# A change to a kernel

A Trainium2 kernel in raw Bass. Each change is traced through the code before it is run; then its result is given, and at the end why.

## The inputs

From the reference program:

~~~python
kernel_name = 'mk_perceiver_d2_seqx_r2_98d705'
~~~

The reference program's inputs, by name, type and shape:

~~~text
x: float32 [4, 128, 512]
ctx_1024: float32 [4, 2048, 512]
mask_1x1xSxS2_bk0: bool [1, 1, 128, 2048]
L0_xattn_Wq: float32 [512, 512]
L0_xattn_bq: float32 [512]
L0_xattn_Wk: float32 [512, 512]
L0_xattn_bk: float32 [512]
L0_xattn_Wv: float32 [512, 512]
L0_xattn_bv: float32 [512]
L0_xattn_Wo: float32 [512, 512]
L0_xattn_bo: float32 [512]
L0_attn_w_attn: float32 [512, 2056]
L0_attn_w_proj: float32 [1024, 512]
L0_attn_ln_w: float32 [64]
L0_ffn_rw1: float32 [512, 2048]
L0_ffn_rb1: float32 [2048]
L0_ffn_rw2: float32 [2048, 8]
L0_ffn_rb2: float32 [8]
L0_ffn_w1: float32 [8, 512, 2048]
L0_ffn_b1: float32 [8, 2048]
L0_ffn_w2: float32 [8, 2048, 512]
L0_ffn_b2: float32 [8, 512]
L1_xattn_Wq: float32 [512, 512]
L1_xattn_bq: float32 [512]
L1_xattn_Wk: float32 [512, 512]
L1_xattn_bk: float32 [512]
L1_xattn_Wv: float32 [512, 512]
L1_xattn_bv: float32 [512]
L1_xattn_Wo: float32 [512, 512]
L1_xattn_bo: float32 [512]
L1_xattn_gamma: float32 [512]
L1_xattn_beta: float32 [512]
L1_attn_ln_w: float32 [512]
L1_attn_ln_b: float32 [512]
L1_attn_tmk: float32 [512]
L1_attn_tmv: float32 [512]
L1_attn_tmr: float32 [512]
L1_attn_decay_w: float32 [512]
L1_attn_Wk: float32 [512, 512]
L1_attn_Wv: float32 [512, 512]
L1_attn_Wr: float32 [512, 512]
L1_attn_Wo: float32 [512, 512]
L1_ffn_router_w: float32 [512, 8]
L1_ffn_router_b: float32 [8]
L1_ffn_we_gate: float32 [8, 512, 512]
L1_ffn_we_up: float32 [8, 512, 512]
L1_ffn_we_down: float32 [8, 512, 512]
~~~

## The kernel

This version passes the check below. Parts that the changes do not touch are left out, as marked.

~~~python
from contextlib import ExitStack
import numpy as np
import concourse.bass as bass
from concourse import mybir
from concourse.alu_op_type import AluOpType as ALU
ACT = mybir.ActivationFunctionType
AX = mybir.AxisListType
F32 = mybir.dt.float32
F32R = mybir.dt.float32r
U8 = mybir.dt.uint8
U32 = mybir.dt.uint32
P = 128
D = 512
C = D // P
NB = 4
# ... lines 16 to 18 left out
HD = D // HEADS
# ... lines 20 to 23 left out
NE = 8
# ... lines 25 to 27 left out
class Mem:
    def __init__(self, nc, ctx, stage, spent):
        self.nc, self.ctx, self.stage = nc, ctx, stage
        self.sems = []
        ctx.callback(lambda: spent.extend(self.sems))
    def sb(self, name, shape, dt=F32):
        return self.ctx.enter_context(self.nc.sbuf_tensor(f"{self.stage}_{name}", shape, dt))
# ... lines 35 to 42 left out
    def __init__(self, engine, sem, turn=0, per_turn=0):
        self.engine, self.sem, self.base, self.n = engine, sem, turn * per_turn, 0
    def then(self, ins):
        self.mark(ins)
        self.engine.wait_ge(self.sem, self.base + self.n)
# ... lines 48 to 52 left out
def f32(ap):
    return ap.bitcast(F32)
def three_products(pe, out, w_hi, w_lo, m_hi, m_lo, start, stop, check=True):
    pe.matmul(out, w_hi, m_hi, start=start, stop=False, skip_group_check=not check)
    pe.matmul(out, w_hi, m_lo, start=False, stop=False, skip_group_check=not check)
    return pe.matmul(out, w_lo, m_hi, start=False, stop=stop, skip_group_check=not check)
def keep_busy(pe, k, bank, n):
    for _ in range(2 * n):
        pe.matmul(bank[:, 0:2 * P], k["warm"][:, 0:P], k["warm"][:], start=True, stop=True)
# ... lines 62 to 79 left out
def finish_rows(nc, dve, k, squared, n, twice=False):
# ... lines 81 to 109 left out
def after(engine, sem, n):
    if n > 0:
        engine.wait_ge(sem, n)
def stage_cross(nc, k, name, t, L, x, x_in, mask, norm, prefetch):
# ... lines 114 to 121 left out
    LAG = 2
# ... lines 123 to 127 left out
    with ExitStack() as ctx:
# ... lines 129 to 163 left out
        var_done, std_done, xn_done, x_turned, xT_done = (sem(s) for s in ("var", "std", "xn_done", "x_turned", "xT_done"))
# ... lines 165 to 170 left out
        a_turned, aT_done, out_made, out_read = (sem(s) for s in ("a_turned", "aT_done", "out_made", "out_read"))
        done, acc_scaled, early_scaled, early_joined, late_joined = (sem(s) for s in ("done", "acc_scaled", "early_scaled", "early_joined", "late_joined"))
        ps = k["ps"]
        S, TB, OB, KV = ps[0:4], ps[4:6], ps[6], ps[7]
        QB = (S[2], OB, TB[1], TB[0])
        YB = (KV, KV, KV, S[3])
        HALF = C * D // 2
# ... lines 178 to 184 left out
        if norm:
            gamma_row, beta_row = spare[:, 2, :], spare[:, 3, :]
            y = (spare[:, 0, :], spare[:, 1, :], spare[:, 3, :], pr[:, 0, 0, :])
            yvar, ystd, summed, squared = (sem(s) for s in ("yvar", "ystd", "summed", "squared"))
        with nc.Block() as block:
            @block.sync
            def _(sp):
                if x_in is not None:
                    for i in range(2):
                        part_of = slice(i * HALF, (i + 1) * HALF)
# ... lines 195 to 227 left out
            def _(pool):
                clear_spent(nc, k["spent"])
                def low_part(g, c):
                    pool.wait_ge(chi_done, C * g + c + 1)
                    nc.gpsimd.tensor_tensor(clo[g % 2][:, c, :], raw[:, c, :], f32(chi[g % 2][:, c, :]), ALU.subtract) \
                        .then_inc(clo_done, 1)
# ... lines 234 to 278 left out
            def _(pe):
# ... lines 280 to 294 left out
                def project_v(g, n):
# ... lines 296 to 302 left out
                    to = TB[at] if at < LAG else KV
# ... lines 304 to 323 left out
                def scores(u):
# ... lines 325 to 330 left out
                    for i, (q_part, k_part) in enumerate(((qhi, khi), (qhi, klo), (qlo, khi))):
                        for h in range(HPT):
                            rows = slice(h * HD, (h + 1) * HD)
# ... lines 334 to 454 left out
            def _(dve):
# ... lines 456 to 488 left out
                    nc.vector.tensor_scalar(manyr, k["ones"][:], many[:, 0:1], None, ALU.mult).then_inc(any_done, 1)
# ... lines 490 to 524 left out
                def keep_output(u):
# ... lines 526 to 532 left out
                    to = acc[:, b % 2, :] if i == 0 else part[:, i % 2, :]
# ... lines 534 to 545 left out
                def fold_max(g):
# ... lines 547 to 550 left out
                    new, here = low_run[:, i % 2, :], nmax[:, b % 2, i, :]
# ... lines 552 to 837 left out
        S = {}
# ... lines 839 to 844 left out
        ps, ps2 = k["ps"], k["ps2"]
# ... lines 846 to 1271 left out
def stage_experts(nc, k, name, t, x, x_out, xg, od, layer, prefetch, second):
    HT = HID // P if layer == 0 else C
    GR = HT // C
    MORE = (2 * TOK - 1) // P
    NT = NE + MORE
    NG = NT * GR
    RW = 7 if layer == 0 else 6
    PAIRS = 5
    EARLY_LANDED = 0 if layer == 0 else 2
# ... lines 1281 to 1286 stand in the diff
        stream = [(0, 0), (0, 1)]
        for g in range(2, NG):
# ... lines 1289 to 1297 left out
    place = {block: n for n, block in enumerate(stream)}
    ps_of = k["ps"]
    with ExitStack() as ctx:
# ... lines 1301 to 1311 left out
        whi = [k["home"][0]] + [m.sb(f"whi{i + 1}", [P, n, C * D], F32R) for i, n in enumerate(sizes)]
        wlo = [k["home"][1]] + [m.sb(f"wlo{i + 1}", [P, n, C * D], F32R) for i, n in enumerate(sizes)]
        def part_of(tiles, kind, g):
            if first:
                return tiles[kind][:, g % 2, :]
            at = place[kind, g] % PAIRS
            return tiles[at // 2][:, at % 2, :]
# ... lines 1319 to 1325 stand in the diff
            return (hhi if c < 2 else hlo)[:, c % 2, :]
        ob = m.sb("ob", [P, 2, D])
        mv, ve = k["mv"], k["ve"][:, 0, :]
        std, rstd = m.sb("std", [P, NB]), m.sb("rstd", [P, NB])
        if first:
            rw1 = big[:].rearrange("p (g c h) -> p g c h", g=GR, c=C)
# ... lines 1332 to 1334 left out
            router = [tile[:].rearrange("p (c h) -> p c h", c=C) for tile in k["land"]] + [rw1[:, g] for g in range(2, GR)]
            b1, b1_more = m.sb("b1", [P, NE * HT]), m.sb("b1_more", [P, MORE, HT])
            b2, weT = m.sb("b2", [NE, D]), xn[0:NE, 3, :]
            we2, we = m.sb("we2", [P, NB, 2, NE]), m.sb("we", [P, NB, NE])
        else:
            raw = own_places
        RT = HT if first else C
# ... lines 1342 to 1358 stand in the diff
        prob = m.sb("prob", [P, NB, 2])
        number, first_slot, more_slot = m.sb("number", [P, NE]), m.sb("first_slot", [P, NE]), m.sb("more_slot", [P, NE])
        full, tile_no = m.sb("full", [P, NE, 3]), m.sb("tile_no", [P, MORE, NE])
        before = m.sb("before", [P, P])
        chosen, taken, seen = m.sb("chosen", [P, NB, 2, NE]), m.sb("taken", [P, NB, NE]), m.sb("seen", [P, NB + 1, NE])
# ... lines 1364 to 1367 left out
        slot_of, slot_f, slot_i = m.sb("slot_of", [P, NB, 2, NE]), m.sb("slot_f", [P, NB, 2]), m.sb("slot_i", [P, NB * 2], U32)
        owner, owner_f, owner_i = m.sb("owner", [P, MORE, NE]), m.sb("owner_f", [P, MORE]), m.sb("owner_i", [P, MORE], U32)
# ... lines 1370 to 1376 stand in the diff
        hi_done, lo_done = [m.sem(f"hi{i}") for i in range(KINDS)], [m.sem(f"lo{i}") for i in range(KINDS)]
        x_turned, xhi_done, xlo_done = m.sem("x_turned"), m.sem("xhi"), m.sem("xlo")
        hid_made, up_made, kept, h_turned, silu_done = (m.sem(n) for n in ("hid", "up", "kept", "h_turned", "silu"))
        hhi_done, hlo_done, out_made, out_kept = (m.sem(n) for n in ("hhi", "hlo", "out_made", "out_kept"))
# ... lines 1381 to 1392 stand in the diff
                owners = {}
                def load(n):
                    kind, g = stream[n]
                    if n >= RW:
                        old_kind, old_g = stream[n - RW]
                        sp.wait_ge(lo_done[old_kind], old_g + 1)
                    i, r = g // GR, g % GR
                    src = t[names[kind]][i * GR + r] if i < NE else \
# ... lines 1401 to 1445 left out
                for i, src in enumerate(prefetch):
                    place_n = max(n for n in range(len(stream)) if n % RW == own - 2 + i)
                    kind, g = stream[place_n]
# ... lines 1449 to 1478 left out
                    nc.gpsimd.tensor_tensor(xn_lo[:, b, :], xn[:, b, :], f32(xn_hi[:, b, :]), ALU.subtract).then_inc(s_["xn_lo"], 1)
# ... lines 1480 to 1491 left out
            def _(pe):
# ... lines 1493 to 1511 left out
                def to_logits(rows, g, n):
                    if first:
                        pe.wait_ge(s_["h_read"], C * (g + 1))
                    for q in range(C):
                        if not first and q < 2:
                            pe.wait_ge(s_["xT"], q + 1)
                        elif not first:
                            pe.wait_ge(s_["xT_late"], q - 1)
# ... lines 1520 to 1540 left out
                keep_busy(pe, k, ps[4], 12 if first else 8)
                pe.wait_ge(s_["cut"], 9)
                pe.wait_ge(s_["taken"], 1)
# ... lines 1544 to 1569 stand in the diff
                    for b in range(NB):
                        last = pe.transpose(ps[7][0:NE, b * P:(b + 1) * P], we[:, b, :], k["ident"][:])
                    last.then_inc(s_["we_turned"], 1)
# ... lines 1573 to 1577 left out
                def join_late(l):
                    pe.wait_ge(out_kept, EARLY + l + 1)
                    if l == 0:
                        pe.wait_ge(s_["late_kept"], LATE)
                        pe.wait_ge(xlo_done, NT)
                        if first:
                            pe.wait_ge(s_["b_in"], 32)
                            pe.wait_ge(s_["weT"], 1)
                    for b in range(NB):
# ... lines 1587 to 1590 left out
                        if l == LATE - 1:
                            last.then_inc(s_["y_made"], 1)
                def turn_x(i):
                    for c, (a, b) in enumerate(CHUNK):
                        if i == a:
                            pe.wait_ge(xg_in[c], 16)
                    after(pe, xlo_done, i)
                    for c in range(C):
                        last = pe.transpose(XB[:, c * P:(c + 1) * P], rows_in[:, i - 1, c * P:(c + 1) * P], k["ident"][:])
# ... lines 1600 to 1618 stand in the diff
                    if first:
                        after(pe, silu_done, g - 1)
                    else:
                        after(pe, hlo_done, g)
                    to = TB[g % 2] if first else TB[0]
                    for r in range(C):
                        last = pe.transpose(to[:, r * P:(r + 1) * P], hc[:, g % 2, r * P:(r + 1) * P], k["ident"][:])
# ... lines 1626 to 1645 stand in the diff
                            after(pe, kept, g - 1)
                            expand(HB[g % 2], 0, g).then_inc(hid_made, 1)
                        if 1 <= g <= NG:
# ... lines 1649 to 1652 left out
                        if g % GR == 2 and g // GR + 1 < NT:
# ... lines 1654 to 1658 left out
                        if g == GR - 1:
                            turn_weights()
                else:
                    for g in range(NG + 1):
                        if g == 1:
                            turn_h(0)
                        if g < NG:
                            after(pe, silu_done, g)
# ... lines 1667 to 1681 stand in the diff
                            join_late(0)
                        if g >= 1:
                            contract(g - 1)
                join_late(LATE - 1)
                def first_values():
                    pe.wait_ge(k["ahead"]["lo"], 2)
# ... lines 1688 to 1695 left out
            def _(act):
                def high(kind, g):
# ... lines 1698 to 1704 left out
                    elif n >= PAIRS:
                        old_kind, old_g = stream[n - PAIRS]
                        act.wait_ge((hid_made, up_made, out_made)[old_kind], old_g + 1)
                    elif n == PAIRS - 1:
                        act.wait_ge(x_turned, 2)
                    nc.scalar.copy(part_of(whi, kind, g), raw[n % RW]).then_inc(hi_done[kind], 1)
                def high_x(i):
                    act.wait_ge(x_turned, i + 1)
                    if first:
# ... lines 1714 to 1720 stand in the diff
                    act.wait_ge(x_turned, 1 if first else 2)
                    nc.scalar.copy(late_T[:, l, :], LB[l][:]).then_inc(s_["late_kept"], 1)
                def store(i):
# ... lines 1724 to 1726 left out
                def high_rows():
                    for b in range(NB):
                        act.wait_ge(s_["xn"], b + 1)
                        nc.scalar.copy(xn_hi[:, b, :], xn[:, b, :]).then_inc(s_["xn_hi"], 1)
                def high_router(g):
# ... lines 1732 to 1736 left out
                    nc.scalar.copy(whi[1][:, g % 2, :].rearrange("p (c h) -> p c h", c=C), router[g]).then_inc(rhi_done, 1)
                if first:
                    high_router(0)
                    for c in range(C):
                        act.wait_ge(s_["turned"], c + 1)
                        nc.scalar.copy(xT_hi(c), ps[c][:]).then_inc(s_["xThi"], 1)
# ... lines 1743 to 1754 left out
                else:
                    high_rows()
                    for c in (2, 3):
                        act.wait_ge(s_["turned"], c + 1)
                        nc.scalar.copy(xT[:, c, :], ps[c][:]).then_inc(s_["xT_late"], 1)
# ... lines 1760 to 1767 left out
                def late_distances():
                    act.wait_ge(s_["low_slots"], 1)
                    for b in range(NB):
                        for i, to in enumerate((late_of, late_2nd)):
                            nc.scalar.activation(to[:, :, b * P:(b + 1) * P], in_late[:], ACT.Abs, bias=low_slot[:, b, i:i + 1]) \
                                .then_inc(s_["late_apart"], 1)
                def late_shares():
                    act.wait_ge(s_["late_apart"], 2 * NB)
                    act.wait_ge(s_["low_prob"], 1)
                    for b in range(NB):
                        for i, to in enumerate((late_of, late_2nd)):
                            nc.scalar.activation(to[:, :, b * P:(b + 1) * P], to[:, :, b * P:(b + 1) * P], ACT.Relu,
# ... lines 1780 to 1785 stand in the diff
                    for g in range(NG + 2):
                        if g < NG:
                            act.wait_ge(hid_made, g + 1)
                            after(act, h_turned, g - 1)
                            nc.scalar.copy(hc[:, g % 2, :], HB[g % 2][:]).then_inc(kept, 1)
                        if 1 <= g <= NG:
# ... lines 1792 to 1794 left out
                            if j == NE * GR:
                                act.wait_ge(s_["b1_more"], 16 * MORE)
# ... lines 1797 to 1814 left out
                    for n, i in enumerate((1, 0)):
                        act.wait_ge(hid_made, NG - 1 + n)
                        act.wait_ge(k["landed"][i], 16 * ahead_landings[i])
                        nc.scalar.copy(k["home"][0][:, n, :], k["land"][i][:]).then_inc(k["ahead"]["hi"], 1)
# ... lines 1819 to 1822 left out
                else:
                    for g in range(NG + 1):
# ... lines 1825 to 1828 left out
                        if g >= 1:
                            act.wait_ge(h_turned, g)
                            after(act, out_made, g - 2)
# ... lines 1832 to 1842 stand in the diff
                            high(2, g)
                        if g >= 1:
                            act.wait_ge(out_made, g)
                            after(act, od_done[(g - 1) % 2], 16 * ((g - 1) // 2))
# ... lines 1847 to 1853 stand in the diff
            def _(dve):
                s = Steps(dve, s_["dstep"])
                dve.wait_ge(s_["std"], 1)
                s.then(nc.vector.reciprocal(rstd[:], std[:]))
                for b in range(NB):
                    nc.vector.tensor_scalar(xn[:, b, :], x[:, b, :], mv[:, b, 0:1], rstd[:, b:b + 1],
                                            ALU.subtract, ALU.mult).then_inc(s_["xn"], 1)
# ... lines 1861 to 1867 left out
                for c in range(C):
                    if first:
                        dve.wait_ge(s_["xThi"], c + 1)
                        nc.vector.tensor_tensor(xT_lo(c), ps[c][:], f32(xT_hi(c)), ALU.subtract).then_inc(s_["xT"], 1)
# ... lines 1872 to 1874 left out
                def low(kind, g):
                    n = place[kind, g]
                    dve.wait_ge(hi_done[kind], g + 1)
                    nc.vector.tensor_tensor(part_of(wlo, kind, g), raw[n % RW], f32(part_of(whi, kind, g)), ALU.subtract).then_inc(lo_done[kind], 1)
# ... lines 1879 to 1897 left out
                nc.vector.tensor_tensor(gap[:], best[:, :, 1], best[:, :, 0], ALU.subtract).then_inc(s_["gap"], 1)
# ... lines 1899 to 1901 left out
                s.then(nc.vector.tensor_tensor(chosen[:], number[:].unsqueeze(1).unsqueeze(1).to_broadcast([P, NB, 2, NE]),
                                               bidf[:, :, 0:2].unsqueeze(3).to_broadcast([P, NB, 2, NE]), ALU.is_equal))
                nc.vector.tensor_tensor(taken[:], chosen[:, :, 0, :], chosen[:, :, 1, :], ALU.add).then_inc(s_["taken"], 1)
                dve.wait_ge(s_["taken"], 1)
                s.mark(nc.vector.tensor_copy(seen[:, 1, :], taken[:, 0, :]))
                s.mark(nc.vector.tensor_tensor(pair[:], taken[:, 2, :], taken[:, 3, :], ALU.add))
                s.then(nc.vector.tensor_tensor(seen[:, 2, :], taken[:, 0, :], taken[:, 1, :], ALU.add))
# ... lines 1909 to 1922 stand in the diff
                s.then(nc.vector.tensor_tensor_scan(extra_end[:], k["ones"][:, 0:NE], extra[:], 0.0, ALU.mult, ALU.add))
                s.then(nc.vector.tensor_tensor(extra_at[:], extra_end[:], extra[:], ALU.subtract))
                s.then(nc.vector.scalar_tensor_tensor(out=jump[:], in0=extra_at[:], scalar=float(P), in1=more_slot[:],
                                                      op0=ALU.mult, op1=ALU.add))
                s.then(nc.vector.scalar_tensor_tensor(out=slot2[:], in0=rank[:], scalar=float(P),
# ... lines 1928 to 1933 left out
                def find_owners():
                    s.then(nc.vector.tensor_tensor(owner[:], extra_end[:].unsqueeze(1).to_broadcast([P, MORE, NE]), tile_no[:], ALU.is_le))
                    s.then(nc.vector.tensor_reduce(owner_f[:], owner[:], AX.X, ALU.add))
                    nc.vector.tensor_scalar(owner_i[:], owner_f[:], float(NE - 1), None, ALU.min).then_inc(s_["owners"], 1)
                def probabilities():
                    dve.wait_ge(s_["e2"], 1)
                    s.then(nc.vector.tensor_scalar_add(e1[:], e2[:], 1.0))
                    s.then(nc.vector.reciprocal(prob[:, :, 0], e1[:]))
                    s.then(nc.vector.tensor_tensor(prob[:, :, 1], e2[:], prob[:, :, 0], ALU.mult))
                    if not first:
                        nc.vector.tensor_scalar(low_prob[:], prob[:], -1.0, None, ALU.mult).then_inc(s_["low_prob"], 1)
                def low_part(kind, c):
                    at = slice(c * D, (c + 1) * D)
                    n = place[kind, 0]
                    dve.wait_ge(hi_done[kind], 1)
                    nc.vector.tensor_tensor(part_of(wlo, kind, 0)[:, at], raw[n % RW][:, at], f32(part_of(whi, kind, 0)[:, at]), ALU.subtract) \
                        .then_inc(lo_part if c < C - 1 else lo_done[kind], 1)
                def low_first_x():
                    dve.wait_ge(x_turned, 1)
                    nc.vector.tensor_copy(xTlo[:, 0, :], XLO[0][:]).then_inc(xlo_done, 1)
                def weigh_pairs():
                    if first:
                        s.then(nc.vector.tensor_tensor(we2[:], chosen[:], prob[:].unsqueeze(3).to_broadcast([P, NB, 2, NE]), ALU.mult))
                        nc.vector.tensor_tensor(we[:], we2[:, :, 0, :], we2[:, :, 1, :], ALU.add).then_inc(s_["we"], 1)
                    s.then(nc.vector.tensor_scalar(kept_f[:], slot_f[:], float(EARLY * P), None, ALU.is_lt))
                    s.mark(nc.vector.tensor_tensor(kept_prob[:], kept_f[:], prob[:], ALU.mult))
                    s.then(nc.vector.tensor_tensor(back_f[:], kept_f[:], slot_f[:], ALU.mult))
                    nc.vector.tensor_copy(back_i[:], back_f[:].rearrange("p b k -> p (b k)")).then_inc(s_["probs"], 1)
                def keep_weights():
                    if first:
                        dve.wait_ge(s_["we_turned"], 1)
                        dve.wait_ge(s_["scattered"], 16 * 2 * NB)
# ... lines 1966 to 1974 stand in the diff
                    last.then_inc(xlo_done, 1)
                def keep_out(i):
                    dve.wait_ge(out_made, GR * (i + 1))
                    after(dve, od_done[i % 2], 16 * (i // 2))
                    nc.vector.tensor_copy(ob[:, i % 2, :], OB[i % 2][:]).then_inc(out_kept, 1)
                def low_ahead():
                    for n, i in enumerate((1, 0)):
                        dve.wait_ge(hid_made, NG - 1 + n)
                        dve.wait_ge(k["ahead"]["hi"], n + 1)
                        nc.vector.tensor_tensor(k["home"][1][:, n, :], k["land"][i][:], f32(k["home"][0][:, n, :]), ALU.subtract) \
                            .then_inc(k["ahead"]["lo"], 1)
# ... lines 1986 to 1996 left out
                def add_late():
                    if not first:
                        dve.wait_ge(s_["late_near"], 2 * NB)
                    for l in range(LATE):
                        nc.vector.tensor_tensor(late_of[:, l, :], late_of[:, l, :], late_2nd[:, l, :], ALU.add).then_inc(s_["late_made"], 1)
                if first:
                    probabilities()
                    low_first_x()
                    late_by_comparison()
                    add_late()
                    find_owners()
                    weigh_pairs()
# ... lines 2009 to 2023 stand in the diff
                            keep_weights()
                        if 1 <= g <= NG:
                            j = g - 1
                            dve.wait_ge(silu_done, j + 1)
                            after(dve, out_made, j - 1)
                            nc.vector.tensor_copy(hhi[:, j % 2, :], act_h[:, j % 2, :]).then_inc(hhi_done, 1)
                            dve.wait_ge(hhi_done, j + 1)
                            nc.vector.tensor_tensor(hlo[:, j % 2, :], act_h[:, j % 2, :], f32(hhi[:, j % 2, :]), ALU.subtract) \
                                .then_inc(hlo_done, 1)
# ... lines 2033 to 2042 left out
                        if g >= 2 and (g - 2) % GR == GR - 1:
                            keep_out((g - 2) // GR)
                else:
                    for g in range(NG + 1):
                        if g >= 1:
# ... lines 2048 to 2070 stand in the diff
                    if not first:
                        add_back(b)
                    dve.wait_ge(s_["y_made"], b + 1)
# ... lines 2074 to 2079 left out
def stage_rwkv(nc, k, t, x, x_out, prefetch):
    KINDS = 3
    with ExitStack() as ctx:
# ... lines 2083 to 2087 left out
        hi, lo = ([m.sb(f"{n}{i}", [P, C, NB, P], F32R) for i in range(KINDS)] for n in ("hi", "lo"))
# ... lines 2089 to 2091 left out
        whi, wlo = ([tile[:, i, :].rearrange("p (c n) -> p c n", c=C) for i in range(2)]
                    + [m.sb(f"{n}{i}", [P, C, D], F32R)[:] for i in range(2, KINDS + 1)] for n, tile in zip(("whi", "wlo"), k["home"]))
# ... lines 2094 to 2103 left out
        s_ = {n: m.sem(n) for n in ("c_in", "dstep", "std", "zn", "turned", "zT", "decay", "rise", "blend", "hi", "lo",
                                    "whi", "wlo", "v_made", "vT", "k_made", "kv", "state", "shi", "slo", "r_made", "r", "o_made",
                                    "rate", "done", "stored", "grown", "xz", "summed", "squared")}
        w_in = [m.sem(f"w_in{i}") for i in range(KINDS + 1)]
        ps = k["ps"]
# ... lines 2109 to 2224 left out
                    nc.vector.tensor_tensor(wlo[i][:], raw[i % 2], f32(whi[i][:]), ALU.subtract).then_inc(s_["wlo"], 1)
# ... lines 2226 to 2232 left out
                    nc.vector.tensor_tensor(lo[i][:, c], blend[:, c % 2], f32(hi[i][:, c]), ALU.subtract).then_inc(s_["lo"], 1)
# ... lines 2234 to 2280 left out
def build(nc, t, out, stages=99):
    def dram(name, shape, dt=F32):
        return nc.dram_tensor(name, shape, dt, kind="Internal").ap()
    slots = (NE + (2 * TOK - 1) // P) * P
    xg, od = dram("slot_rows", (slots, D)), dram("slot_outputs", (slots, D))
    with ExitStack() as ctx:
        k = {
            "ident": ctx.enter_context(nc.sbuf_tensor("ident", [P, P], F32)),
            "ones": ctx.enter_context(nc.sbuf_tensor("ones", [P, P], F32)),
            "warm": ctx.enter_context(nc.sbuf_tensor("warm", [P, 2 * P], F32R)),
            "stats": ctx.enter_context(nc.sbuf_tensor("row_stats", [P, NB, 6], F32)),
            "mv": ctx.enter_context(nc.sbuf_tensor("row_mv", [P, NB, 2], F32)),
            "ve": ctx.enter_context(nc.sbuf_tensor("row_ve", [P, 2, NB], F32)),
            "low_mean": ctx.enter_context(nc.sbuf_tensor("low_mean", [P, NB], F32)),
            "row_var": ctx.enter_context(nc.sbuf_tensor("row_var", [P, NB], F32)),
            "home": [ctx.enter_context(nc.sbuf_tensor(n, [P, 2, C * D], F32R)) for n in ("home_hi", "home_lo")],
            "land": [ctx.enter_context(nc.sbuf_tensor(f"land{i}", [P, C * D], F32)) for i in range(2)],
            "landed": [nc.alloc_semaphore(f"landed{i}") for i in range(2)],
            "landings": [0, 0],
            "ahead": {n: nc.alloc_semaphore(f"ahead_{n}") for n in ("hi", "lo", "v")},
            "spent": [],
# ... lines 2302 to 2310 stand in the diff
            nxt = (t["L1_attn_Wv"],) if layer == 1 else (t["L0_attn_w_attn"][:, :, 0:D], t["L0_attn_w_attn"][:, :, D:2 * D])
            stage_cross(nc, k, f"c{layer}", t, f"L{layer}_xattn_", rows, x_in, mask, layer == 1, nxt)
# ... lines 2313 to 2380 left out
~~~

## The check

Each version is built for the chip and then run in the instruction-level simulator with its race detector on. The run must end, and the outputs must be finite and agree with the reference within bounds. A version can fail by a data race, a semaphore race, a deadlock, NaN or inf, wrong values, a read of memory that it has not written, or a refusal by the build. The simulator fills memory that was never written with NaN and refuses most reads of bytes that still belong to an earlier tile. The race detector takes semaphore waits and drains, with what follows from them, as order. Queue order serves between TensorE's matmuls and transposes, except in the row-tile case below; on another engine it does not order a compute instruction's write after an earlier compute instruction's read, whatever the distance. It also counts as data races, when nothing orders them, two engines on one PSUM bank and 32-partition quadrant, reads included; two matmuls from different row tiles of one tiling mode into one bank and quadrant; and two Pool instructions in which different Q7 cores both read or both write the same 16 partitions, the cores being counted from each operand's start partition. A wait on an engine's compute instruction covers its earlier compute instructions. Most reads of SBUF or PSUM bytes last written under another tensor's name are refused, padding included.

## Change 1, to the kernel above

~~~diff
--- before.py
+++ after.py
@@ -1281,6 +1281,7 @@
     first = layer == 0
     LATE = 2
     EARLY = NT - LATE
+    PICKED = 1 if layer == 0 else 3
     names = ("L0_ffn_w1", "L0_ffn_w2") if first else ("L1_ffn_we_gate", "L1_ffn_we_up", "L1_ffn_we_down")
     KINDS = len(names)
     if first:
@@ -1319,7 +1320,8 @@
         xn, xT = m.sb("xn", [P, NB, D]), m.sb("xT", [P, C, TOK])
         xThi, xTlo = m.sb("xThi", [P, 2, C * P], F32R), m.sb("xTlo", [P, 2, C * P], F32R)
         hc, act_h = xT[:, 0:2, :], xT[:, 2:4, :]
-        hhi, hlo = m.sb("hhi", [P, 2, C * P], F32R), m.sb("hlo", [P, 2, C * P], F32R)
+        h4 = m.sb("h4", [P, 4, C * P], F32R)
+        hhi, hlo = h4[:, 0:2, :], h4[:, 2:4, :]
         def xT_hi(c):
             return (xThi if c < 2 else xTlo)[:, c % 2, :]
         def xT_lo(c):
@@ -1342,17 +1344,18 @@
         rw2, rw2_wide = m.sb("rw2", [P, RT, NE]), ob[:, 1, 0:RT * HD].rearrange("p (j e) -> p j e", j=RT)
         rb2, fold = m.sb("rb2", [P, NE]), m.sb("fold", [P, NE])
         part = ob[:, 0, :]
-        here = hlo[:, 0, :].rearrange("p (b t) -> p b t", b=NB)
+        here = hlo[:, 0, :].rearrange("p (b t) -> p b t", b=NB) if first else \
+            h4[:].rearrange("p i n -> p (i n)")[:, 0:NB * PICKED * P].rearrange("p (b t) -> p b t", b=NB)
+        picked = k["ps4"][:].rearrange("p (c n) -> p c n", c=C)
         xn_hi, xn_lo = (tile[KINDS - 1][:, 1 if first else 0, :].rearrange("p (b d) -> p b d", b=NB) for tile in (whi, wlo))
         XLO = (ps_of[4], ps_of[5])
-        here_next = hlo[:, 1, :].rearrange("p (b t) -> p b t", b=NB)
         late_of, late_2nd = rows_in[:, 9:9 + LATE, :], rows_in[:, 9 + LATE:9 + 2 * LATE, :]
         late_T = xn[:, 0:LATE, :]
         in_tile, in_late = m.sb("in_tile", [P, P]), m.sb("in_late", [P, LATE, P])
         kept_f, back_f, back_i = m.sb("kept_f", [P, NB, 2]), m.sb("back_f", [P, NB, 2]), m.sb("back_i", [P, NB * 2], U32)
         kept_prob = m.sb("kept_prob", [P, NB, 2])
         table, lo_part = m.sb("table", [P, 1]), m.sem("lo_part")
-        low_slot, turn, low_prob = (m.sb(n, [P, NB, 2]) for n in ("low_slot", "turn", "low_prob"))
+        low_slot, low_prob, turn = m.sb("low_slot", [P, NB, 2]), m.sb("low_prob", [P, NB, 2]), m.sb("turn", [P, NB, 3])
         logit, rank = m.sb("logit", [P, NB, NE]), m.sb("rank", [P, NB, NE])
         best, bidx, bidf = m.sb("best", [P, NB, 8]), m.sb("bidx", [P, NB, 8], U32), m.sb("bidf", [P, NB, 8])
         gap, e2, e1 = m.sb("gap", [P, NB]), m.sb("e2", [P, NB]), m.sb("e1", [P, NB])
@@ -1370,7 +1373,7 @@
         raw_in = [m.sem(f"raw{i}") for i in range(RW)]
         s_ = {n: m.sem(n) for n in ("rw_in", "b_in", "wide", "folds", "xThi", "here", "late_made", "probs", "late_turned", "late_kept", "dstep", "std", "xn", "turned", "xT", "h_made", "h_read", "logits_made",
                                     "logits_kept", "logits", "gap", "e2", "filled", "cut", "taken", "seen", "ranked", "slots", "owners", "scattered",
-                                    "we", "we_turned", "weT", "y_made", "y_added", "b1_more", "out", "stored", "summed", "squared", "low_slots", "next", "late_apart", "low_prob", "late_near", "xn_hi", "xn_lo", "xT_late")}
+                                    "we", "we_turned", "weT", "y_made", "y_added", "b1_more", "out", "stored", "summed", "squared", "low_slots", "late_apart", "low_prob", "late_near", "xn_hi", "xn_lo", "xT_late")}
         xg_in = [m.sem(f"xg{i}") for i in range(4)]
         r1_in = [m.sem(f"r1_in{i}") for i in range(GR)]
         rhi_done, rlo_done = m.sem("rhi"), m.sem("rlo")
@@ -1381,12 +1384,13 @@
         od_done = [m.sem(f"od{i}") for i in range(2)]
         back_in = [m.sem(f"back{i}") for i in range(NB)]
         RWN = 48 if first else 32
-        CHUNK = ((1, 3), (3, 7), (7, 11), (11, NT)) if first else ((2, 4), (4, 7), (7, 11), (11, NT))
+        CHUNK = ((1, 3), (3, 7), (7, 11), (11, NT)) if first else ((3, 4), (4, 7), (7, 11), (11, NT))
         ps = k["ps"]
         HB, TB, OB, XB = ps[0:2], ps[2:4], ps[4:6], ps[6]
         LB = (ps[7], ps[5] if first else ps[3])
         GB, UB = ps[0], ps[1]
         JB = (ps[0], ps[1], ps[6], ps[7])
+        CB = ps[5] if first else ps[2]
         with nc.Block() as block:
             @block.sync
             def _(sp):
@@ -1544,26 +1548,26 @@
                 pe.matmul(ps[6][:, 0:NB * NE], before[:], taken[:].rearrange("p b e -> p (b e)"), start=True, stop=False)
                 pe.wait_ge(s_["seen"], 2)
                 pe.matmul(ps[6][:, 0:NB * NE], k["ones"][:], seen[:, 0:NB, :].rearrange("p b e -> p (b e)"), start=False, stop=True)
-                pe.matmul(ps[5][:, 0:NE], k["ones"][:], seen[:, NB, :], start=True, stop=True).then_inc(s_["ranked"], 1)
-                keep_busy(pe, k, ps[4], 2)
-                def place(i, taker, b):
-                    for to, rows in ((XB, xn_hi), (XLO[i], xn_lo)):
-                        for c in range(C):
-                            last = pe.matmul(to[:, c * P:(c + 1) * P], rows[:, b, c * P:(c + 1) * P], taker[:, b, :],
-                                             start=(b == 0 and c == 0), stop=(b == NB - 1), skip_group_check=True)
-                    return last
+                pe.matmul(CB[:, 0:NE], k["ones"][:], seen[:, NB, :], start=True, stop=True).then_inc(s_["ranked"], 1)
+                keep_busy(pe, k, ps[4] if first else ps[3], 4)
                 def place_first():
                     for b in range(NB):
                         pe.wait_ge(s_["here"], b + 1)
                         pe.wait_ge(s_["xn_lo"], b + 1)
-                        last = place(0, here, b)
+                        for to, rows in ((XB, xn_hi), (XLO[0], xn_lo)):
+                            for c in range(C):
+                                last = pe.matmul(to[:, c * P:(c + 1) * P], rows[:, b, c * P:(c + 1) * P], here[:, b, :],
+                                                 start=(b == 0 and c == 0), stop=(b == NB - 1), skip_group_check=True)
                     last.then_inc(x_turned, 1)
-                def place_next():
-                    pe.wait_ge(xhi_done, 1)
+                def place_three():
                     for b in range(NB):
-                        pe.wait_ge(s_["next"], b + 1)
-                        last = place(1, here_next, b)
-                    last.then_inc(x_turned, 1)
+                        pe.wait_ge(s_["here"], PICKED * (b + 1))
+                        pe.wait_ge(s_["xn_lo"], b + 1)
+                        for c in range(C):
+                            for n, rows in enumerate((xn_hi, xn_lo)):
+                                last = pe.matmul(picked[:, c, 0:PICKED * P], rows[:, b, c * P:(c + 1) * P], here[:, b, :],
+                                                 start=(b == 0 and n == 0), stop=(b == NB - 1 and n == 1), skip_group_check=True)
+                    last.then_inc(x_turned, PICKED)
                 def turn_weights():
                     pe.wait_ge(s_["we"], 1)
                     pe.wait_ge(s_["late_kept"], LATE)
@@ -1600,19 +1604,28 @@
                     last.then_inc(x_turned, 1)
                 def expand(bank, kind, g):
                     i = g // GR
-                    if first or g > 0:
+                    hi, lo = part_of(whi, kind, g), part_of(wlo, kind, g)
+                    if first:
                         pe.wait_ge(lo_done[kind], g + 1)
+                        pe.wait_ge(xhi_done, i + 1)
+                        pe.wait_ge(xlo_done, i + 1)
+                        for c in range(C):
+                            last = three_products(pe, bank[:], xThi[:, i % 2, c * P:(c + 1) * P], xTlo[:, i % 2, c * P:(c + 1) * P],
+                                                  hi[:, c * D:(c + 1) * D], lo[:, c * D:(c + 1) * D], c == 0, c == C - 1)
+                        return last
+                    pe.wait_ge(hi_done[kind], g + 1)
                     pe.wait_ge(xhi_done, i + 1)
+                    for c in range(C):
+                        pe.matmul(bank[:], xThi[:, i % 2, c * P:(c + 1) * P], hi[:, c * D:(c + 1) * D], start=(c == 0), stop=False)
                     pe.wait_ge(xlo_done, i + 1)
                     for c in range(C):
-                        if not first and g == 0:
-                            if c < C - 1:
-                                pe.wait_ge(lo_part, kind * (C - 1) + c + 1)
-                            else:
-                                pe.wait_ge(lo_done[kind], 1)
-                        last = three_products(pe, bank[:], xThi[:, i % 2, c * P:(c + 1) * P], xTlo[:, i % 2, c * P:(c + 1) * P],
-                                              part_of(whi, kind, g)[:, c * D:(c + 1) * D], part_of(wlo, kind, g)[:, c * D:(c + 1) * D],
-                                              c == 0, c == C - 1)
+                        pe.matmul(bank[:], xTlo[:, i % 2, c * P:(c + 1) * P], hi[:, c * D:(c + 1) * D], start=False, stop=False)
+                    for c in range(C):
+                        if g == 0 and c < C - 1:
+                            pe.wait_ge(lo_part, kind * (C - 1) + c + 1)
+                        elif g == 0 or c == 0:
+                            pe.wait_ge(lo_done[kind], g + 1)
+                        last = pe.matmul(bank[:], xThi[:, i % 2, c * P:(c + 1) * P], lo[:, c * D:(c + 1) * D], start=False, stop=(c == C - 1))
                     return last
                 def turn_h(g):
                     pe.wait_ge(kept, g + 1)
@@ -1626,20 +1639,38 @@
                     last.then_inc(h_turned, 1)
                 def contract(g):
                     i, j = g // GR, g % GR
-                    pe.wait_ge(lo_done[KINDS - 1], g + 1)
-                    pe.wait_ge(hlo_done, g + 1)
+                    hi, lo = part_of(whi, KINDS - 1, g), part_of(wlo, KINDS - 1, g)
                     if j == 0:
                         after(pe, out_kept, i - 1)
                         if first and i == 1:
                             pe.wait_ge(s_["late_kept"], LATE)
+                    if first:
+                        pe.wait_ge(lo_done[KINDS - 1], g + 1)
+                        pe.wait_ge(hlo_done, g + 1)
+                        for r in range(C):
+                            last = three_products(pe, OB[i % 2][:], hhi[:, g % 2, r * P:(r + 1) * P], hlo[:, g % 2, r * P:(r + 1) * P],
+                                                  hi[:, r * D:(r + 1) * D], lo[:, r * D:(r + 1) * D],
+                                                  j == 0 and r == 0, j == GR - 1 and r == C - 1)
+                        last.then_inc(out_made, 1)
+                        return
+                    if g == 0:
+                        pe.wait_ge(xlo_done, PICKED)
+                    pe.wait_ge(hi_done[KINDS - 1], g + 1)
+                    pe.wait_ge(hhi_done, g + 1)
                     for r in range(C):
-                        last = three_products(pe, OB[i % 2][:], hhi[:, g % 2, r * P:(r + 1) * P], hlo[:, g % 2, r * P:(r + 1) * P],
-                                              part_of(whi, KINDS - 1, g)[:, r * D:(r + 1) * D],
-                                              part_of(wlo, KINDS - 1, g)[:, r * D:(r + 1) * D],
-                                              j == 0 and r == 0, j == GR - 1 and r == C - 1)
+                        pe.matmul(OB[g % 2][:], hhi[:, g % 2, r * P:(r + 1) * P], hi[:, r * D:(r + 1) * D], start=(r == 0), stop=False)
+                    pe.wait_ge(hlo_done, g + 1)
+                    for r in range(C):
+                        pe.matmul(OB[g % 2][:], hlo[:, g % 2, r * P:(r + 1) * P], hi[:, r * D:(r + 1) * D], start=False, stop=False)
+                    pe.wait_ge(lo_done[KINDS - 1], g + 1)
+                    for r in range(C):
+                        last = pe.matmul(OB[g % 2][:], hhi[:, g % 2, r * P:(r + 1) * P], lo[:, r * D:(r + 1) * D], start=False, stop=(r == C - 1))
                     last.then_inc(out_made, 1)
-                place_first()
-                keep_busy(pe, k, ps[2], 2)
+                if first:
+                    place_first()
+                else:
+                    place_three()
+                keep_busy(pe, k, ps[2], 3)
                 if first:
                     for g in range(NG + 2):
                         if g < NG:
@@ -1667,15 +1698,12 @@
                             expand(GB, 0, g).then_inc(hid_made, 1)
                         if g >= 2:
                             turn_h(g - 1)
-                        if 1 <= g < NT - 1:
+                        if PICKED <= g + 1 < NT:
                             turn_x(g + 1)
                         if g < NG:
                             after(pe, kept, g)
                             expand(UB, 1, g).then_inc(up_made, 1)
-                        if g == 0:
-                            place_next()
-                            keep_busy(pe, k, ps[7], 2)
-                        if g == 2:
+                        if g == 3:
                             for l in range(LATE):
                                 turn_late(l)
                         if g == NG:
@@ -1714,7 +1742,10 @@
                         after(act, hid_made, GR * (i - 1))
                     else:
                         after(act, up_made, i - 1)
-                    nc.scalar.copy(xThi[:, i % 2, :], XB[:]).then_inc(xhi_done, 1)
+                    if first or i >= PICKED:
+                        nc.scalar.copy(xThi[:, i % 2, :], XB[:]).then_inc(xhi_done, 1)
+                    else:
+                        nc.scalar.copy(xThi[:, i % 2, :].rearrange("p (c t) -> p c t", c=C), picked[:, :, i * P:(i + 1) * P]).then_inc(xhi_done, 1)
                 def keep_late(l):
                     act.wait_ge(s_["late_turned"], l + 1)
                     act.wait_ge(s_["scattered"], 16 * 2 * NB)
@@ -1780,6 +1811,7 @@
                                                  bias=prob[:, b, i:i + 1], scale=low_prob[:, b, i:i + 1]).then_inc(s_["late_near"], 1)
                 high_x(0)
                 if not first:
+                    high_x(1)
                     late_distances()
                 if first:
                     act.wait_ge(s_["b_in"], 32)
@@ -1832,11 +1864,11 @@
                             nc.scalar.copy(hhi[:, (g - 1) % 2, :], TB[0][:]).then_inc(hhi_done, 1)
                         if 0 < g < NG - 1:
                             high(0, g + 1)
-                        if 1 <= g < NT - 1:
+                        if PICKED <= g + 1 < NT:
                             high_x(g + 1)
                         if g == 0:
                             late_shares()
-                            high_x(1)
+                            high_x(2)
                         if 0 < g < NG - 1:
                             high(1, g + 1)
                         if g < NG:
@@ -1847,7 +1879,7 @@
                             nc.scalar.copy(ob[:, (g - 1) % 2, :], OB[(g - 1) % 2][:]).then_inc(out_kept, 1)
                         if 1 <= g <= EARLY:
                             store(g - 1)
-                        if g == 2:
+                        if g == 3:
                             for l in range(LATE):
                                 keep_late(l)
             @block.vector
@@ -1909,14 +1941,16 @@
                 nc.vector.tensor_tensor(seen[:, 3, :], seen[:, 2, :], taken[:, 2, :], ALU.add).then_inc(s_["seen"], 1)
                 nc.vector.tensor_tensor(seen[:, 4, :], seen[:, 2, :], pair[:], ALU.add).then_inc(s_["seen"], 1)
                 dve.wait_ge(s_["ranked"], 1)
-                count = ps[5][:, 0:NE]
-                def pick(to, e, made):
+                count = CB[:, 0:NE]
+                def pick():
                     for b in range(NB):
-                        nc.vector.tensor_scalar(to[:, b, :], in_tile[:], turn[:, b, e:e + 1], -1.0, ALU.subtract, ALU.is_equal).then_inc(made, 1)
+                        for e in range(PICKED):
+                            nc.vector.tensor_scalar(here[:, b, e * P:(e + 1) * P], in_tile[:], turn[:, b, e:e + 1], -1.0,
+                                                    ALU.subtract, ALU.is_equal).then_inc(s_["here"], 1)
                 s.then(nc.vector.tensor_copy(rank[:], ps[6][:, 0:NB * NE].rearrange("p (b e) -> p b e", b=NB)))
-                s.then(nc.vector.scalar_tensor_tensor(out=turn[:], in0=rank[:, :, 0:2], scalar=1.0, in1=taken[:, :, 0:2],
+                s.then(nc.vector.scalar_tensor_tensor(out=turn[:], in0=rank[:, :, 0:3], scalar=1.0, in1=taken[:, :, 0:3],
                                                       op0=ALU.add, op1=ALU.mult))
-                pick(here, 0, s_["here"])
+                pick()
                 s.mark(nc.vector.tensor_tensor(slot[:], rank[:], first_slot[:].unsqueeze(1).to_broadcast([P, NB, NE]), ALU.add))
                 s.then(nc.vector.tensor_tensor(over[:], count.unsqueeze(2).to_broadcast([P, NE, 3]), full[:], ALU.is_gt))
                 s.then(nc.vector.tensor_reduce(extra[:], over[:], AX.X, ALU.add))
@@ -1966,9 +2000,10 @@
                         dve.wait_ge(x_turned, 1)
                         nc.vector.tensor_copy(weT, ps[7][0:NE, :]).then_inc(s_["weT"], 1)
                 def low_x(i):
-                    if i < (1 if first else 2):
-                        dve.wait_ge(x_turned, i + 1)
-                        last = nc.vector.tensor_copy(xTlo[:, i % 2, :], XLO[i][:])
+                    if not first and i < PICKED:
+                        dve.wait_ge(xhi_done, i + 1)
+                        last = nc.vector.tensor_tensor(xTlo[:, i % 2, :].rearrange("p (c t) -> p c t", c=C), picked[:, :, i * P:(i + 1) * P],
+                                                       f32(xThi[:, i % 2, :]).rearrange("p (c t) -> p c t", c=C), ALU.subtract)
                     else:
                         dve.wait_ge(xhi_done, i + 1)
                         last = nc.vector.tensor_tensor(xTlo[:, i % 2, :], XB[:], f32(xThi[:, i % 2, :]), ALU.subtract)
@@ -2009,15 +2044,14 @@
                     low(1, 0)
                 else:
                     nc.vector.tensor_scalar(low_slot[:], slot_f[:], -1.0, None, ALU.mult).then_inc(s_["low_slots"], 1)
-                    low_part(0, 0)
-                    low_part(0, 1)
-                    low_first_x()
-                    low_part(0, 2)
-                    low_part(0, 3)
+                    for c in range(C - 1):
+                        low_part(0, c)
+                    low_x(0)
+                    probabilities()
+                    low_part(0, C - 1)
                     for c in range(C):
                         low_part(1, c)
-                    probabilities()
-                    pick(here_next, 1, s_["next"])
+                    low_x(1)
                 if first:
                     for g in range(NG + 2):
                         if g == GR + 1:
@@ -2048,23 +2082,24 @@
                             dve.wait_ge(hhi_done, g)
                             nc.vector.tensor_tensor(hlo[:, (g - 1) % 2, :], TB[0][:], f32(hhi[:, (g - 1) % 2, :]), ALU.subtract) \
                                 .then_inc(hlo_done, 1)
-                        if g == 1:
+                        if g == 2:
                             add_late()
+                            find_owners()
+                        if g == 3:
+                            weigh_pairs()
                         if g + 1 < NG:
                             low(0, g + 1)
-                        if 1 <= g < NT - 1:
+                        if PICKED <= g + 1 < NT:
                             low_x(g + 1)
                         if g < NG:
                             dve.wait_ge(up_made, g + 1)
                             dve.wait_ge(silu_done, g + 1)
                             after(dve, h_turned, g - 1)
                             nc.vector.tensor_tensor(hc[:, g % 2, :], act_h[:, g % 2, :], UB[:], ALU.mult).then_inc(kept, 1)
-                        if g == 0:
-                            find_owners()
-                            weigh_pairs()
-                            low_x(1)
                         if g + 1 < NG:
                             low(1, g + 1)
+                        if g == 0:
+                            low_x(2)
                         if g < NG:
                             low(2, g)
                 for b in range(NB):
@@ -2302,9 +2337,9 @@
             "root": ctx.enter_context(nc.sbuf_tensor("root", [P, 1], F32)),
         }
         k["ps2"] = [ctx.enter_context(nc.psum_tensor(f"wide{i}", [P, 2 * 512], F32)) for i in range(2)]
-        one = [ctx.enter_context(nc.psum_tensor(f"bank{i}", [P, 512], F32)) for i in range(4, 8)]
+        k["ps4"] = ctx.enter_context(nc.psum_tensor("bank", [P, 4 * 512], F32))
         k["ps"] = [k["ps2"][0][:, 0:512], k["ps2"][0][:, 512:1024], k["ps2"][1][:, 0:512], k["ps2"][1][:, 512:1024]] \
-            + [x[:, :] for x in one]
+            + [k["ps4"][:, i * 512:(i + 1) * 512] for i in range(4)]
         stage_constants(nc, k)
         rows = ctx.enter_context(nc.sbuf_tensor("rows", [P, NB, D], F32))
         def cross(layer, x_in, mask):
~~~

### Trace

1. The diff, in order.
 - `PICKED` is 1 in layer 0 and 3 in layer 1.
 - `hhi` and `hlo` become halves of one `h4` of the same total size.
 - In layer 1, `here` is columns 0 to 1535 of `h4`. `picked` views `ps4` as four banks. `here_next` goes, and `turn` widens to three experts.
 - Semaphore `next` goes. The first `CHUNK` in layer 1 starts at 3. `CB` is `ps[5]` or `ps[2]`.
 - PE: counts go to `CB`, the warming bank is `ps[4]` or `ps[3]`, and `place_three` replaces `place_first` and `place_next` in layer 1. `expand` and `contract` are split by part, and a `keep_busy` on `ps[2]` follows.
 - PE loop: `turn_x` starts at g=2 and `turn_late` runs at g=3.
 - ACT: `high_x` reads `picked` for i<3. `high_x(1)` is moved before the loop, `high_x(2)` to g=0 and `keep_late` to g=3.
 - DVE: `pick` makes three comparisons per b, `low_x` subtracts from `picked`, and the helpers are moved.
 - build: one four-bank PSUM tensor replaces four one-bank tensors.

2. Shapes and banks. `ps4` is [128, 2048] fp32, 8 KiB per partition. With the two 4 KiB `wide` tensors that makes 16 KiB, all of PSUM. `picked[:, c, 0:384]` is 1536 bytes inside bank 4+c, so each matmul stays within one bank. `here[:, b, :]` is 384 columns, and 4*384 = 1536 fits in the 2048 columns of `h4`. The shapes close.

3. Accumulation in `place_three`. For each c, `start` is set only at b=0, n=0, and each c has its own bank. The Trainium skill's PSUM page says `first_mm` clears the bits of a whole bank on the written quadrants. The order is c outer, n inner, so bank 4+c is cleared once, at its first matmul, and the next seven add. No group clears another's bits. This closes.

4. Counts. `here` gets 3 increments per b, 12 in all, and PE waits for 3, 6, 9, 12. `x_turned` rises by 3 at the end. ACT waits for 1, 2, 3 in `high_x(0..2)`. `turn_x(3)` runs at g=2 and adds the fourth; `high_x(3)` at g=2 waits for 4. `xg_in[0]` is awaited at i=3, the new start of `CHUNK`. The counts agree.

5. Reuse of `h4`. The first `hhi` write is `nc.scalar.copy(hhi[:, (g - 1) % 2, :], TB[0][:])` at g=1, behind `act.wait_ge(h_turned, g)`. `h_turned` comes from a transpose later on PE than `place_three`, and a wait on an engine's compute instruction covers its earlier compute instructions. The reads of `here` are therefore over. This closes.

6. Who reads banks 4 to 7 after `place_three`, and are the readers ordered? In layer 1 ACT runs `high_x(0)`, then `high_x(1)`. The waits of `high_x(1)` are `act.wait_ge(x_turned, i + 1)`, that is 2, and `after(act, up_made, i - 1)`, that is 0 and so no wait. It then reads `picked[:, :, 128:256]`, which touches all four banks on all 128 partitions.
 DVE runs `low_x(0)` with `dve.wait_ge(xhi_done, i + 1)`, that is 1. It then reads `picked[:, :, 0:128]`, in the same four banks.
 The increment to 1 is from `high_x(0)`, so that pair is ordered. `high_x(1)` waits for nothing that DVE does at or after `low_x(0)`: `xlo_done` is not awaited on ACT there. `low_x(0)` does not wait for `xhi_done` 2. The two reads are unordered.

7. Does it matter, both being reads of disjoint columns? The Trainium skill's PSUM page states that ScalarE and VectorE reading one bank and quadrant at once collide, reads against reads and disjoint columns included. The check counts this as a data race. Before the change ACT read `XB` (bank 6) and DVE read `XLO[i]` (bank 4 or 5), so the pair was in different banks. The new layout puts every picked expert's rows in all four banks.

8. The next pair. ACT's `high_x(2)` waits for `up_made` 1. `expand(UB, 1, 0)` needs `xhi_done` 1, `xlo_done` 1 and `lo_done[1]` 1. DVE runs `low_x(1)` after the last `low_part(1, c)`, so `lo_done[1]` 1 comes before it and does not cover it. `high_x(2)` and `low_x(1)` read the same banks with no order either.

9. The count bank. DVE reads `count = CB[:, 0:NE]`, `ps[2]` in layer 1, in the `over` comparison, which follows `pick()` and `slot`. PE's last waits in `place_three` are `here` 12 and `xn_lo` 4. After the placing matmuls comes `keep_busy(pe, k, ps[2], 3)`, which writes `ps[2][:, 0:256]`. `here` 12 comes from `pick()`, before the `over` read. Only `xn_lo`, made on Pool behind lines left out, could add an order; the printed Pool line does not depend on `over`. So PE may overwrite the counts while or before DVE reads them. That is a second race, and possibly wrong expert counts. In layer 0 the counts are in `ps[5]`, so the write to `ps[2]` is harmless.

10. Release of the banks to PE. `contract(0)` writes `ps[4]` after `pe.wait_ge(xlo_done, PICKED)`, that is 3. Each `low_x(i)` waits for `xhi_done` i+1, so both engines' reads of `picked` are over. `turn_x(3)` does `after(pe, xlo_done, 3)` before writing `ps[6]`. `turn_late` at g=3 writes `ps[7]` and `ps[3]` later still. These close.

11. Overwrites in `xThi` and `xTlo`. `high_x(2)` writes `xThi[:, 0]` after `up_made` 1, when both expands of tile 0 are done. `low_x(2)` on DVE follows `dve.wait_ge(up_made, 1)`, so `xTlo[:, 0]` is free.

12. Is there a cycle at g=0? PE's first `expand` needs `xhi_done` 1, `lo_part` 1 to 3 and `lo_done[0]` 1. DVE supplies these before the `low_part(1, c)` calls. `contract(0)` at g=1 needs `xlo_done` 3, from `low_x(2)` at DVE g=0, which needs ACT's `high_x(2)`, which needs `up_made` 1 from PE g=0. There is no cycle in the printed lines.

13. Weighing. Step 6 is missing order between two printed instructions, whatever the timing, and step 8 repeats it. Step 9 puts an unordered PE write on the count read, and on PE's side it may be met even earlier. All are PSUM races in layer 1. Wrong values could follow only from step 9. The forecast is a data race on PSUM.

Verdict before the run: it fails with a data race (chance of passing: 4 in 100).

### Result

The version failed with a data race.

~~~text
PsumBankConflict: PSUM bank conflict (core 0): PE WRITE(wide1) and the earlier DVE READ(wide1) both use PSUM bank 2, partitions 0-31, and nothing orders them: the earlier instruction is DVE instruction #2246 and engine PE is only synchronized with DVE instructions through #2244.
Prior Instruction I-26573 : DVE TensorTensor out=[dt.float32@moe1_over_set:[[24, 128], [1, 24]]] in=[dt.float32@wide1_set:[[1024, 128], [1, 8], [0, 3]], dt.float32@moe1_full_set:[[24, 128], [1, 24]]] op=AluOpType.is_gt  update:S[moe1_dstep]++1
Current Instruction I-25188 :  PE Matmult out=[dt.float32@wide1_set:[[1024, 128], [1, 256]]] in=[dt.float32r@warm_set:[[256, 128], [1, 256]], dt.float32r@warm_set:[[256, 128], [1, 128]]] start_tensor_calc=True stop_tensor_calc=True tile_size=(128, 128) tile_position=(0, 0) 
~~~

## Trying a fix

Step 9 found it: `keep_busy(pe, k, ps[2], 3)` is PE's WRITE(wide1) in bank 2, unordered with DVE #2246, the `is_gt` count read; PE is synchronized only through #2244. Warming needs another bank in layer 1. Steps 6 and 8 need `high_x` to await the previous `low_x`.

~~~diff
--- before.py
+++ after.py
@@ -1671,5 +1671,5 @@
                 else:
                     place_three()
-                keep_busy(pe, k, ps[2], 3)
+                keep_busy(pe, k, ps[2] if first else ps[3], 3)
                 if first:
                     for g in range(NG + 2):
@@ -1746,4 +1746,5 @@
                         nc.scalar.copy(xThi[:, i % 2, :], XB[:]).then_inc(xhi_done, 1)
                     else:
+                        after(act, xlo_done, i)
                         nc.scalar.copy(xThi[:, i % 2, :].rearrange("p (c t) -> p c t", c=C), picked[:, :, i * P:(i + 1) * P]).then_inc(xhi_done, 1)
                 def keep_late(l):
~~~

Layer 1 now warms on `ps[3]`, already warmed before placing; the next `ps[2]` write, `turn_h(0)`, awaits `kept`, which follows the count read. Reads of `picked` alternate between ACT and DVE. The new waits form no cycle if, as is likely, `high(0, 0)` precedes `high_x(1)` in left-out lines. The moved `find_owners` and `weigh_pairs`, whose consumers are left out, may hide a second fault, but passing is more likely. Chance of passing: 77 in 100.

The patched version passed the check.

The run confirms that the warming on `ps[3]` and the added waits pass together; the patched version was not run on a chip. The bank move cures the reported fault, and `after(act, xlo_done, i)` orders the `picked` reads; neither hunk was run alone. ACT gives up reading `picked` for the next tile while DVE still reads it for the last. The try guessed that `high(0, 0)` precedes `high_x(1)` in left-out lines.

## Why change 1 failed

The deciding rule is the check's: two engines on one bank and quadrant need an order, and it serves steps 6 and 8 as well. Before the change the counts stood in `ps[5]`. `place_first` wrote `ps[6]` and `ps[4]`, the warming wrote `ps[2]`, and `place_next`, which wrote `ps[5]`, waited for `s_["next"]`, raised after the count read.

The Trainium skill's PSUM page makes it a chip hazard too: an overlap raises `PSUM_COLLISION` and spoils the read, and an earlier PE write would replace the counts. How often a chip would meet it was not run.

The trace in hindsight. Step 9 decided it: it named the bank, both instructions and the insufficient `here` 12. The result also settles its doubt about `xn_lo`: that wait added no order that covers the count read.

Step 13 is false in "Wrong values could follow only from step 9": by the PSUM page cited in step 7, colliding ScalarE and VectorE reads mostly return wrong data, so steps 6 and 8 could give them too.

Steps 6 and 8 named further races, which the message does not name. They are likely real, and the patched version lacks them: `after(act, xlo_done, i)` orders each pair. No run showed them alone. The same wait orders a pair that step 11 passed over: `high_x(2)` overwrites `xThi[:, 0]`, which `low_x(0)` reads on DVE. There `up_made` 1 already gave the order, since the first `expand` waits for `xlo_done` 1.

Step 10's words on `turn_late` rest partly on its left-out body. Step 12 is inexact in "DVE supplies these": `xhi_done` 1 comes from ACT's `high_x(0)`, and the first `expand` also needs `xlo_done` 1, from DVE's `low_x(0)`; its finding of no cycle stands.

To carry over. When a change moves a PSUM result to another bank, list every later access to that bank by an engine other than the result's reader, warming matmuls included. For each, check that some wait, direct or through other engines, covers the read itself and not merely an earlier instruction.
